# A change to a kernel

A Trainium2 kernel in raw Bass. Each change is traced through the code before it is run; then its result is given, and at the end why.

## The inputs

From the reference program:

~~~python
kernel_name = 'mk_adj_ffn_d2_adj_r2_6a599c'
~~~

The reference program's inputs, by name, type and shape:

~~~text
x: float32 [128, 128, 128]
adj: int32 [128, 128, 128]
L0_gnn_W: float32 [128, 128]
L0_gnn_a_1: float32 [128, 1]
L0_gnn_a_2: float32 [128, 1]
L0_gnn_a_12: float32 [128, 128]
L0_gnn_W_1: float32 [128, 128]
L0_gnn_W_2: float32 [128, 128]
L0_ffn_gate_w: float32 [128, 8]
L0_ffn_gate_b: float32 [8]
L0_ffn_w1: float32 [8, 128, 512]
L0_ffn_b1: float32 [8, 512]
L0_ffn_w2: float32 [8, 512, 128]
L0_ffn_b2: float32 [8, 128]
L1_gnn_W: float32 [128, 128]
L1_gnn_a: float32 [2, 128]
L1_gnn_bias: float32 [128]
L1_ffn_W_gat: float32 [128, 16]
L1_ffn_att_src: float32 [4, 4]
L1_ffn_att_dst: float32 [4, 4]
L1_ffn_b_gat: float32 [16]
L1_ffn_ln_gamma: float32 [16]
L1_ffn_ln_beta: float32 [16]
L1_ffn_W1: float32 [4, 128, 256]
L1_ffn_b1: float32 [4, 256]
L1_ffn_W2: float32 [4, 256, 128]
L1_ffn_b2: float32 [4, 128]
L1_ffn_edge_index: int32 [2, 524288]
~~~

## The kernel

This version passes the check below. Parts that the changes do not touch are left out, as marked.

~~~python
import math
from contextlib import ExitStack
import concourse.bass as bass
from concourse import mybir
ALU = mybir.AluOpType
ACT = mybir.ActivationFunctionType
F32 = mybir.dt.float32
BF16 = mybir.dt.bfloat16
I32 = mybir.dt.int32
U32 = mybir.dt.uint32
AX_X = mybir.AxisListType.X
P = 128
GRAPHS = NODES = FEAT = 128
PER = 4
GROUPS = GRAPHS // PER
WIDE = PER * FEAT
EPS = 1e-5
SLOPE = 0.2
TOKENS = GRAPHS * NODES
EXPERTS = 8
# ... lines 21 to 33 left out
FAN = 64
SEARCHES = 2 * NODES
HEADS = 4
TOP_EXPERTS = 4
GAT = HEADS * TOP_EXPERTS
ROW = GAT + HEADS
TAB = ROW + HEADS
WINDOW = 40
# ... lines 42 to 45 left out
UNIT = 4
UNITS = GRAPHS // UNIT
MATES = 2
PAIRS = UNIT // MATES
# ... lines 50 to 53 left out
SLOT = FEAT + 2
# ... lines 55 to 63 left out
def across(ap, n):
    return bass.AP(ap.tensor, 0, [[0, P], [1, n]])
def live(n, total=GROUPS):
    return not isinstance(n, int) or 0 <= n < total
def normalise(act, out, x, rstd, shift, g):
    for u in range(PER):
        b = g * PER + u
        last = act.activation(out[:, u, :], x[:, bass.ds(b, 1), :].rearrange("p o f -> p (o f)"), ACT.Identity,
                              bias=shift[:, bass.ds(b, 1)], scale=rstd[:, bass.ds(b, 1)])
# ... lines 73 to 76 left out
        last = dve.bn_stats(stats[:, bass.ds(q, 1), :].rearrange("p o s -> p (o s)"), x[:, bass.ds(q, 1), :].rearrange("p o f -> p (o f)"))
    return last
class Norm:
    def __init__(self, sem, tag, stats, scratch, rstd, shift, before=None):
# ... lines 81 to 86 left out
        self.stats, self.scratch, self.rstd, self.shift = stats, scratch, rstd, shift
    def dve_before_root(self, dve):
# ... lines 89 to 96 left out
        dve.scalar_tensor_tensor(s[:, 2, :], s[:, 0, :], 1.0 / FEAT, s[:, 1, :], ALU.mult, ALU.add).then_inc(self.made, 1)
# ... lines 98 to 102 left out
    def dve_behind_root(self, dve):
        s, t = self.scratch, self.stats
        dve.wait_ge(self.rooted, self.turn + 1)
        dve.reciprocal(self.rstd[:, :], s[:, 1, :]).then_inc(self.made, 1)
        dve.tensor_tensor(s[:, 0, :], t[:, :, 1], t[:, :, 4], ALU.add).then_inc(self.made, 1)
        dve.wait_ge(self.made, self.steps + 7)
        dve.scalar_tensor_tensor(self.shift[:, :], s[:, 0, :], -0.5, self.rstd[:, :], ALU.mult, ALU.mult).then_inc(self.done, 1)
class Attention:
    def __init__(self, sem, layer, x, masked, stats, rstd, shift, ident, w, view, small, banks, masked_s, key_made):
        def s(name):
            return sem(f"g{layer}_{name}")
        self.first = layer == 0
        self.x, self.masked, self.stats, self.rstd, self.shift, self.ident, self.w = x, masked, stats, rstd, shift, ident, w
# ... lines 116 to 129 stand in the diff
        self.scored, self.low_s, self.score_s, self.below_s, self.exped, self.probs_turned, self.probsT_s, self.out_s = map(
            s, ("scored", "low", "score", "below", "exped", "probs_turned", "probsT", "out"))
        self.shared, self.held, self.under_s, self.grown_s, self.elu, self.updated, self.stats_s = map(
            s, ("shared", "held", "under", "grown", "elu", "updated", "stats"))
        self.masked_s = masked_s
    def act_step(self, act, n, u):
            m, b, a, f = n - 1, n + 2, n + 3, n + 4
            if live(n):
                act.wait_ge(self.probs_turned, n + 1)
                ge(act, self.out_s, n)
                act.activation(self.probsT[:, :, :], self.b_probsT[:, :, :], ACT.Copy).then_inc(self.probsT_s, 1)
            if live(b):
                act.wait_ge(self.scored, b + 1)
                ge(act, self.score_s, b)
                act.activation(self.low[:, :, :], self.b_score[:, :, :], ACT.Copy, scale=SLOPE).then_inc(self.low_s, 1)
            if live(m) and self.first:
                act.wait_ge(self.held, m + 1)
                act.activation(self.under[:, :, :], self.out[:, :, :], ACT.Relu, scale=-1.0).then_inc(self.under_s, 1)
# ... lines 148 to 154 stand in the diff
                act.activation(self.featT[:, (u + 3) % 2, :, :], self.b_featT[:, :, :], ACT.Copy).then_inc(self.featT_s, 1)
            if live(m) and self.first:
                act.wait_ge(self.under_s, m + 1)
                ge(act, self.updated, m)
                act.activation(self.grown[:, :, :], self.under[:, :, :], ACT.Exp, scale=-1.0).then_inc(self.grown_s, 1)
            if live(f):
                ge(act, self.turned, f - 1)
                normalise(act, self.feat[:, (u + 4) % 2, :, :], self.x, self.rstd, self.shift, f).then_inc(self.normed, 1)
            if live(b):
                act.wait_ge(self.below_s, b + 1)
                ge(act, self.probs_turned, b - 1)
                for v in range(PER):
                    last = act.activation(self.probs[:, (u + 2) % 2, v, :], self.score[:, (u + 2) % 2, v, :], ACT.Exp,
                                          bias=self.below[:, (u + 2) % 2, v:v + 1])
                last.then_inc(self.exped, 1)
            if live(a) and self.first:
                act.wait_ge(self.asked, a + 1)
                ge(act, self.scored, a - 1)
                act.activation(self.queries[:, (u + 3) % 2, :, :], self.b_queries[:, :, :], ACT.Identity, bias=self.w["key_side"]).then_inc(self.queries_s, 1)
    def pe_step(self, pe, n, u, first=None, middle=None):
            w = self.w
            b, a = n + 2, n + 3
            if live(n):
# ... lines 178 to 181 left out
                for v in range(PER):
                    last = pe.transpose(self.b_probsT[:, v, :], self.probs[:, u % 2, v, :], self.ident)
                last.then_inc(self.probs_turned, 1)
            if live(b):
                f = self.featT[:, (u + 2) % 2, :, :]
                ge(pe, self.score_s, b)
                if self.first:
                    pe.wait_ge(self.masked_s, b + 1)
                pe.matmul(self.b_score[:, :, :], w["fill"], self.masked[:, bass.ds(b * PER, PER), :], start=True, stop=False)
                if self.first:
                    pe.wait_ge(self.queries_s, b + 1)
                else:
                    pe.wait_ge(self.featT_s, b + 1)
                    pe.matmul(self.b_score[:, :, :], w["key_side"], f, start=False, stop=False)
                for v in range(PER):
                    if self.first:
                        pe.matmul(self.b_score[:, v, :], self.queries[:, (u + 2) % 2, v, :], f[:, v, :], start=False, stop=False)
                    last = pe.matmul(self.b_score[:, v, :], f[:, v, :], w["query_side"], start=False, stop=(v == PER - 1))
                last.then_inc(self.scored, 1)
            if live(a):
# ... lines 202 to 205 left out
                for v in range(PER):
                    last = pe.transpose(self.b_featT[:, v, :], self.feat[:, (u + 3) % 2, v, :], self.ident)
                last.then_inc(self.turned, 1)
            if live(n):
                pe.wait_ge(self.probsT_s, n + 1)
# ... lines 211 to 218 stand in the diff
            if live(a):
                f = self.featT[:, (u + 3) % 2, :, :]
                pe.wait_ge(self.featT_s, a + 1)
                if self.first:
                    ge(pe, self.queries_s, a)
                    pe.matmul(self.b_queries[:, :, :], w["bilinear"], f, start=True, stop=True).then_inc(self.asked, 1)
                ge(pe, self.right_s, a)
                for v in range(PER):
                    last = pe.matmul(self.b_right[:, v, :, :], f[:, v, :], w["other"], start=True, stop=True)
                last.then_inc(self.righted, 1)
    def dve_held(self, dve, m):
# ... lines 230 to 244 stand in the diff
            return
        dve.wait_ge(self.low_s, b + 1)
        ge(dve, self.exped, b - 1)
        dve.tensor_tensor(self.score[:, b % 2, :, :], self.b_score[:, :, :], self.low[:, :, :], ALU.max).then_inc(self.score_s, 1)
        dve.wait_ge(self.score_s, b + 1)
        dve.tensor_reduce(self.below[:, b % 2, :], self.score[:, b % 2, :, :], AX_X, ALU.max, negate=True).then_inc(self.below_s, 1)
    def dve_biased(self, dve, a):
        if not live(a):
# ... lines 253 to 259 stand in the diff
            return
        mine = self.x[:, m * PER:(m + 1) * PER, :]
        if self.first:
            dve.wait_ge(self.grown_s, m + 1)
            dve.scalar_tensor_tensor(self.out[:, :, :], self.grown[:, :, :], -1.0, self.out[:, :, :], ALU.add, ALU.max).then_inc(self.elu, 1)
# ... lines 265 to 268 left out
class Gate:
    def __init__(self, sem, x, norms, chunk, ident, weight, bias, feat, featT, b_featT, b_out, into):
        self.normed, self.turned, self.featT_s, self.projected, self.kept = (
            sem(f"gate_{n}") for n in ("normed", "turned", "featT", "projected", "kept"))
        self.x, self.norms, self.chunk, self.ident, self.weight, self.bias, self.into = x, norms, chunk, ident, weight, bias, into
        self.feat, self.featT, self.b_featT, self.b_out = feat, featT, b_featT, b_out
    def act_normalise(self, act, g, rstd, shift):
        act.wait_ge(self.norms[g // self.chunk].done, self.norms[g // self.chunk].turn + 1)
        ge(act, self.turned, g - 1)
        normalise(act, self.feat[:, g % 2, :, :], self.x, rstd, shift, g).then_inc(self.normed, 1)
    def pe_turn(self, pe, g):
        pe.wait_ge(self.normed, g + 1)
        ge(pe, self.featT_s, g)
        for v in range(PER):
            last = pe.transpose(self.b_featT[:, v, :], self.feat[:, g % 2, v, :], self.ident)
        last.then_inc(self.turned, 1)
    def act_copy(self, act, g):
        act.wait_ge(self.turned, g + 1)
        ge(act, self.projected, g)
        act.activation(self.featT[:, :, :], self.b_featT[:, :, :], ACT.Copy).then_inc(self.featT_s, 1)
# ... lines 289 to 294 left out
    def dve_keep(self, dve, g):
        dve.wait_ge(self.projected, g + 1)
        at = g % self.chunk * PER
        dve.tensor_tensor(self.into[:, at:at + PER, :], self.b_out[:, :, :], self.bias.unsqueeze(1).to_broadcast([P, PER, EXPERTS]),
                          ALU.add).then_inc(self.kept, 1)
class Projection:
    def __init__(self, sem, tag, x, rstd, shift, ident, weight, cols, into, view, banks, lo=0, turned_in=(0, 1), put_in=(2, 3)):
        self.feat, self.featT = view(lo, 2, PER, FEAT), view(lo + 1024, 2, PER, NODES)
        self.b_featT, self.b_out = ([banks[:, k, :].rearrange("p (v i) -> p v i", v=PER) for k in pair] for pair in (turned_in, put_in))
        self.ahead = len(set(turned_in))
        self.normed, self.turned, self.featT_s, self.projected, self.kept = (
            sem(f"{tag}_{n}") for n in ("normed", "turned", "featT", "projected", "kept"))
        self.x, self.rstd, self.shift, self.ident, self.weight, self.cols, self.into = x, rstd, shift, ident, weight, cols, into
    def act_step(self, act, n, u):
            a, f = n + 1, n + 2
            if live(a):
                act.wait_ge(self.turned, a + 1)
                ge(act, self.projected, a - 1)
                act.activation(self.featT[:, (u + 1) % 2, :, :], self.b_featT[(u + 1) % 2][:, :, :], ACT.Copy).then_inc(self.featT_s, 1)
            if live(f):
                ge(act, self.turned, f - 1)
                normalise(act, self.feat[:, u % 2, :, :], self.x, self.rstd, self.shift, f).then_inc(self.normed, 1)
    def pe_step(self, pe, n, u):
            a = n + 1
            if live(a):
                pe.wait_ge(self.normed, a + 1)
                ge(pe, self.featT_s, a - self.ahead + 1)
                for v in range(PER):
                    last = pe.transpose(self.b_featT[(u + 1) % 2][:, v, :], self.feat[:, (u + 1) % 2, v, :], self.ident)
                last.then_inc(self.turned, 1)
            if live(n):
                pe.wait_ge(self.featT_s, n + 1)
                ge(pe, self.kept, n - self.ahead + 1)
                for v in range(PER):
                    last = pe.matmul(self.b_out[u % 2][:, v, 0:self.cols], self.featT[:, u % 2, v, :], self.weight, start=True, stop=True)
                last.then_inc(self.projected, 1)
    def dve(self, dve, n):
        dve.wait_ge(self.projected, n + 1)
        dve.tensor_scalar(self.into[:, n * PER:(n + 1) * PER, :], self.b_out[n % 2][:, :, 0:self.cols], 1.0, None, ALU.mult).then_inc(self.kept, 1)
def front(nc, sem, a, x, stats, scratch, rstd, shift, masked, tab, W, fills, ident, ones, upto, row_id, wanted, counted, found,
          keys_dram, slots_dram, rows_dram, edges_dram, ids_dram, table_dram):
    with ExitStack() as ctx:
        def sb(name, shape, dt=F32):
            return ctx.enter_context(nc.sbuf_tensor(name, shape, dt))
# ... lines 339 to 343 left out
        row_ids, counts, coarse = sb("row_ids", [P, SEARCHES], U32), sb("counts", [P, SEARCHES]), sb("coarse", [P, FAN])
# ... lines 345 to 347 left out
        att_small = sb("att_small", [P, 16])
        gate_w, gate_b = sb("gate_w", [P, EXPERTS]), sb("gate_b", [P, EXPERTS])
        gat_w, att, att_part = sb("gat_w", [P, TAB]), sb("att", [P, 2, GAT]), sb("att_part", [P, 2, GAT])
        b1, b2 = sb("b1", [P, 2, HC]), sb("b2", [1, 2, FEAT])
        banks = ctx.enter_context(nc.psum_tensor("banks", [P, 8, 512], F32))
        def view(lo, *shape):
            flat = arena[:, lo:lo + math.prod(shape)]
            names = "abcde"[:len(shape)]
            return flat.rearrange(f"p ({' '.join(names)}) -> p {' '.join(names)}", **dict(zip(names, shape)))
        edges_in, x_in, gate_in, gat_in, gat_made, key_made, shifted_ids, part_taken = (
            sem(n) for n in ("edges_in", "x_in", "gate_in", "gat_in", "gat_made", "key_made", "shifted_ids", "part_taken"))
        zeroed, slots_clear, cleared, masked_s = (sem(n) for n in ("zeroed", "slots_clear", "cleared", "masked"))
        adj_in = [sem(f"adj_in{c}") for c in range(ADJ_SLOTS)]
        made, half_ready, turned, copied, sorted_s, keys_out, ids_s, ids_out = (
            sem(f"sort_{n}") for n in ("step", "half_ready", "turned", "copied", "sorted", "keys_out", "ids", "ids_out"))
        norms = [Norm(sem, "gnn0", stats, scratch, rstd, shift)]
# ... lines 364 to 373 stand in the diff
        PROJECTED = {12 + g + g // GATED: g for g in range(GROUPS)}
        LAST_OF = [12 + (c + 1) * GATED - 1 + c for c in range(CHUNKS)]
        x0_norms = []
        for c in range(CHUNKS):
            cols = slice(c * ROWS, (c + 1) * ROWS)
            x0_norms.append(Norm(sem, "x0", stats[:, cols, :], scratch[:, :, cols], rstd[:, cols], shift[:, cols], x0_norms[-1] if c else None))
# ... lines 380 to 384 left out
        sent_feat = view(10792, 2, PER, SLOT)
        logits, resets = view(11832, ROWS, EXPERTS), view(12088, EXPERTS, ROWS + 1)
# ... lines 387 to 389 left out
        grown, work = of(row_ids[:, :].bitcast(F32), 0, ROWS, EXPERTS), of(counts[:, :], 0, ROWS, EXPERTS)
        ahead = of(spare, 1536, EXPERTS, ROWS + 1)
        b_place = banks[:, 1, 128:128 + ROWS * EXPERTS].rearrange("p (e n) -> p e n", e=EXPERTS)
        gate = Gate(sem, x, x0_norms, GATED, ident, gate_w[:, :], gate_b[:, :], of(spare, 0, 2, PER, FEAT), of(spare, 1024, PER, NODES),
                    banks[:, 4, :].rearrange("p (v i) -> p v i", v=PER), banks[:, 1, 0:PER * EXPERTS].rearrange("p (v e) -> p v e", v=PER), logits)
# ... lines 395 to 401 stand in the diff
            gat_norms.append(Norm(sem, "gat", stats[:, cols, :], scratch[:, :, cols], rstd[:, cols], shift[:, cols], gat_norms[-1] if c else None))
        gnn1_norms = []
        for c in range(GROUPS // CHUNK):
            cols = slice(c * CHUNK * PER, (c + 1) * CHUNK * PER)
            gnn1_norms.append(Norm(sem, "gnn1", stats[:, cols, :], scratch[:, :, cols], rstd[:, cols], shift[:, cols], gnn1_norms[-1] if c else None))
# ... lines 407 to 410 left out
        w1, w2 = view(0, 2, HIDDEN), view(1024, 2, HC, FEAT)
        RING = 5
        rows = [view(7168 + k * PER * SLOT, PER, SLOT) for k in range(RING)]
        rowsT, hid, res = view(9768, 2, WIDE), view(2048, 2, HC, WIDE), view(6144, 2, PER, FEAT)
        b_rowsT = banks[:, 0, :].rearrange("p (r i) -> p r i", r=PER)
        b_hid, b_res = banks[:, 1:4, :], banks[:, 4:6, :].rearrange("p u (r i) -> p u r i", r=PER)
        w_in, res_out = ((sem(f"x0_{n}_even"), sem(f"x0_{n}_odd")) for n in ("w", "out"))
        rows_in = [sem(f"x0_rows{k}") for k in range(RING)]
        rows_turned, rowsT_s, hid_mm, hid_s, res_mm, res_s = (sem(f"x0_{n}") for n in ("turned", "rowsT", "hid_mm", "hid", "res_mm", "res"))
# ... lines 420 to 426 stand in the diff
            free = from_to["sorted"][1]
            def part_of(lo, *shape):
                names = "abcd"[:len(shape)]
                return free[:, lo:lo + math.prod(shape)].rearrange(f"p ({' '.join(names)}) -> p {' '.join(names)}", **dict(zip(names, shape)))
# ... lines 431 to 433 left out
            return (hot_node, hot_graph, part_of(lo, 3 * P), part_of(lo + 3 * P, 3 * P).bitcast(I32), part_of(lo + 6 * P, 2, FAN),
                    part_of(lo + 7 * P, 2, FAN).bitcast(I32))
        held, whole, below = (adjacent[:, c, 0:2 * P].bitcast(F32) for c in range(3))
        held_v = held.rearrange("p (q m) -> p q m", m=MATES)
# ... lines 438 to 444 stand in the diff
        HALVED = 4
        THERE_AFTER = {0: -1, 1: 3, 2: 9, 3: 15, 4: 22, 5: 29, 6: 35}
        BACK_AFTER = {0: -1, 1: 3, 2: 9, 3: 15, 4: 23, 5: 30, 6: 36}
        from_to = {}
        block = ctx.enter_context(nc.Block())
        REPEAT = 16
        key, spread_a, spread_b = (view(k * COLS, COLS).bitcast(I32) for k in range(3))
        KEY_PARTS = ((spread_a, 2 * MATES * NODES * (UNITS - 1) << LOG_NODES), (spread_b, 2 * NODES << 6),
# ... lines 453 to 455 left out
        def clear(sp, table, done):
            flat = table.rearrange("(p r) d -> p (r d)", p=P)
            width = math.gcd(flat.shape[1], CLEAR)
            for c in range(clears(table)):
                part = flat[:, c * CLEAR * REPEAT:min((c + 1) * CLEAR * REPEAT, flat.shape[1])].rearrange("p (r w) -> p r w", w=width)
                sp.dma_start(part, zeros[:, 0:width].unsqueeze(1).to_broadcast(list(part.shape))).then_inc(done, 16)
        @block.vector
        def _(dve):
# ... lines 464 to 469 left out
            def link(ins):
                step(ins)
                join()
# ... lines 473 to 484 left out
            def sort():
# ... lines 486 to 497 left out
                for k in range(LOG_COLS, LOG_EDGES + 1):
                    if k > LOG_COLS:
                        for h in (0, 1):
                            cols = slice(h * HALF, (h + 1) * HALF)
# ... lines 502 to 519 left out
                    for h in (0, 1):
                        cols = slice(h * HALF, (h + 1) * HALF)
# ... lines 522 to 548 left out
            dve.wait_ge(edges_in, 32)
            source, target = ping[:, :].bitcast(I32), pong[:, :].bitcast(I32)
            link(dve.tensor_scalar(key, target, 2 * NODES - 1, LOG_NODES + 1, ALU.bitwise_and, ALU.logical_shift_left))
            for c, (part, mask) in enumerate(KEY_PARTS):
                dve.wait_ge(shifted_ids, c + 1)
# ... lines 554 to 559 stand in the diff
            dve.tensor_reduce(gat_w[:, GAT:TAB], att_part[:, :, :].rearrange("p a (h e) -> p (a h) e", h=HEADS), AX_X, ALU.add).then_inc(gat_made, 1)
            dve.wait_ge(x_in, 16)
            for g in range(GROUPS):
                bn(dve, stats, x, g).then_inc(first_stats, 1)
            dve.wait_ge(first_stats, GROUPS)
# ... lines 565 to 572 left out
            def wide(ap):
                return ap.unsqueeze(2).to_broadcast([P, ROWS, EXPERTS])
            def choose(c):
# ... lines 576 to 579 left out
                link2(dve.scalar_tensor_tensor(L, work[:, :, :], 0.0, order[:, :].unsqueeze(1).to_broadcast([P, ROWS, EXPERTS]), ALU.is_equal, ALU.mult))
# ... lines 581 to 587 left out
            def place(c):
                cols = slice(c * ROWS, (c + 1) * ROWS)
                dve.wait_ge(exped, c + 1)
                link2(dve.tensor_reduce(prob[:, :], grown[:, :, :], AX_X, ALU.add))
                link2(dve.reciprocal(prob[:, :], prob[:, :]))
# ... lines 593 to 606 left out
            for n in range(-2, LAST_OF[-1] + 3):
# ... lines 608 to 617 left out
                att0.dve_held(dve, n - 1)
                att0.dve_scores(dve, n + 2)
# ... lines 620 to 623 left out
                att0.dve_updated(dve, n - 1)
                if n >= GATED and n % GATED == 0 and n <= GROUPS:
                    dve.wait_ge(att0.stats_s, n)
# ... lines 627 to 629 left out
            def combine(n):
                dve.wait_ge(came[n % 2], 16 * (n // 2 + 1))
                mine = x[:, n * PER:(n + 1) * PER, :]
                dve.tensor_tensor(mine, mine, got[:, n % 2, :, :], ALU.add).then_inc(added, 1)
                dve.wait_ge(added, n + 1)
                bn(dve, stats, x, n).then_inc(got_stats, 1)
            for _ in sorter:
# ... lines 637 to 642 stand in the diff
            link(dve.tensor_copy(coarse[:, :], table[:, 0:COLS:FAN]))
            step(dve.tensor_scalar(part_i[:, 0, :], coarse[:, :].bitcast(I32), LOG_NODES, MATES - 1, ALU.logical_shift_right, ALU.bitwise_and))
            step(dve.tensor_scalar(part_i[:, 1, :], coarse[:, :].bitcast(I32), LOG_NODES + 7, 8 * NODES - MATES, ALU.logical_shift_right, ALU.bitwise_and))
            join()
            link(dve.tensor_tensor(part_i[:, 1, :], part_i[:, 1, :], part_i[:, 0, :], ALU.bitwise_or))
            link(dve.tensor_scalar(part_i[:, 0, :], coarse[:, :].bitcast(I32), LOG_NODES + 1, NODES - 1, ALU.logical_shift_right, ALU.bitwise_and))
# ... lines 649 to 651 left out
            for c in range(FAN // BATCH):
                ge(dve, counted_s, c - 1)
                cols = slice(c * BATCH, (c + 1) * BATCH)
                dve.tensor_tensor(hot_node[:, c % 2, :, :], span[:, 0:P].unsqueeze(1).to_broadcast([P, BATCH, P]),
                                  part[:, 0, cols].unsqueeze(2).to_broadcast([P, BATCH, P]), ALU.is_equal).then_inc(hot, 1)
                dve.tensor_tensor(hot_graph[:, c % 2, :, :], span[:, P:3 * P].unsqueeze(1).to_broadcast([P, BATCH, 2 * P]),
                                  part[:, 1, cols].unsqueeze(2).to_broadcast([P, BATCH, 2 * P]), ALU.is_equal).then_inc(hot, 1)
                combine(joined)
                joined += 1
            dve.wait_ge(counted_s, FAN // BATCH)
            dve.tensor_copy(held[:, :], b_held).then_inc(rank, 1)
            dve.wait_ge(summed, 2)
            rows_f = found[:, 1, :]
            below_0, below_1 = below[:, 0:P], below[:, P:2 * P]
            link(dve.tensor_copy(whole[:, 0:P], b_whole))
            link(dve.tensor_tensor_scan(below_0, ones[:, 0:1].to_broadcast([P, P]), whole[:, 0:P], 0.0, ALU.mult, ALU.add))
            link(dve.tensor_tensor(below_0, below_0, whole[:, 0:P], ALU.subtract))
# ... lines 669 to 678 left out
            def search():
                n = searched[0]
                searched[0] += 1
                cols = slice(n * SEARCH, (n + 1) * SEARCH)
                dve.wait_ge(fetched_s[n % FETCHED], 16 * SEARCH * (n // FETCHED + 1))
                dve.tensor_tensor(before[:, :, :], fetched[:, n % FETCHED, :, :],
                                  wanted[:, cols].unsqueeze(2).to_broadcast([P, SEARCH, FAN]), ALU.is_lt).then_inc(compared, 1)
# ... lines 686 to 688 left out
            for n in range(-3, GROUPS + 1):
                att1.dve_held(dve, n - 1)
                att1.dve_scores(dve, n + 2)
                att1.dve_biased(dve, n + 3)
                att1.dve_updated(dve, n - 1)
# ... lines 694 to 702 left out
                if n >= CHUNK and n % CHUNK == 0:
                    dve.wait_ge(att1.stats_s, n)
# ... lines 705 to 707 left out
                if n >= LAG:
                    gat.dve(dve, n - LAG)
# ... lines 710 to 720 left out
            for n in range(GROUPS + 1 - LAG, GROUPS):
                gat.dve(dve, n)
                if n % 4 == 3 and searched[0] < SEARCHES // SEARCH:
                    search()
            while searched[0] < SEARCHES // SEARCH:
                search()
            dve.scalar_tensor_tensor(found[:, 0, :], rows_f, float(FAN), counts[:, :], ALU.mult, ALU.add)
        @block.sync
        def _(sp):
            sp.dma_start(ping[:, :].bitcast(I32), a["edges"][0, :].rearrange("(p f) -> p f", p=P)).then_inc(edges_in, 16)
            sp.dma_start(pong[:, :].bitcast(I32), a["edges"][1, :].rearrange("(p f) -> p f", p=P)).then_inc(edges_in, 16)
            sp.dma_start(gat_w[:, 0:GAT], a["gat_w"]).then_inc(gat_in, 16)
# ... lines 733 to 735 left out
            sp.dma_start(gate_b[:, :], across(a["gate_b"], EXPERTS)).then_inc(gate_in, 16)
            for c in range(GROUPS):
                ge(sp, masked_s, c - ADJ_SLOTS + 1)
# ... lines 739 to 752 left out
            for n in range(GROUPS):
                ge(sp, added, n - 1)
                sp.dma_start(got[:, n % 2, :, :], tokens_v[:, n * PER:(n + 1) * PER, :]).then_inc(came[n % 2], 16)
# ... lines 756 to 762 left out
            table_v = table_dram.rearrange("(b i) c -> i b c", i=NODES)
            for c in range(GROUPS // CHUNK):
                cols = slice(c * CHUNK * PER, (c + 1) * CHUNK * PER)
                sp.wait_ge(gat.kept, (c + 1) * CHUNK)
                sp.dma_start(table_v[:, cols, :], tab[:, cols, :]).then_inc(tabled, 16)
            sp.wait_ge(tabled, 16 * (GROUPS // CHUNK))
        @block.tensor
        def _(pe):
            def there_or_back(n):
                pe.wait_ge(half_ready, n + 1)
                for k in range(4):
                    ge(pe, copied, 4 * n + k - 1)
                    for v in range(PER):
                        blk = n % 2 * BLOCKS // 2 + k * PER + v
                        last = pe.transpose(banks[:, 6 + k % 2, v * P:(v + 1) * P], from_to[n][0][:, blk * P:(blk + 1) * P], ident)
# ... lines 778 to 782 left out
            for n in range(-3, LAST_OF[-1] + 2):
# ... lines 784 to 791 left out
                att0.pe_step(pe, n, n % 4, first, middle)
# ... lines 793 to 797 left out
                if n - 1 in LAST_OF:
# ... lines 799 to 801 left out
                    pe.matmul(b_place[:, :, :], ones[:, :], ahead[:, :, 0:ROWS], start=False, stop=True).then_inc(ranked, 1)
            def turn_rows(m):
                pe.wait_ge(rows_in[m % RING], 16 * (m // RING + 1))
                ge(pe, rowsT_s, m)
                for r in range(PER):
                    last = pe.transpose(b_rowsT[:, r, :], rows[m % RING][:, r, 0:FEAT], ident)
# ... lines 808 to 816 left out
            def results(n):
# ... lines 818 to 820 left out
                pe.matmul(b_res[:, n % 2, :, :], ones[0:1, :], b2[:, e % 2, :].unsqueeze(1).to_broadcast([1, PER, FEAT]), start=True, stop=False)
# ... lines 822 to 845 left out
            for c in range(FAN):
                pe.wait_ge(hot, c // BATCH * 2 + 2)
                last = pe.matmul(b_held, hot_node[:, c // BATCH % 2, c % BATCH, :], hot_graph[:, c // BATCH % 2, c % BATCH, :],
                                 start=(c == 0), stop=(c == FAN - 1))
# ... lines 850 to 852 left out
            for to, by in ((b_upto, upto), (b_whole, ones)):
# ... lines 854 to 857 left out
            for n in range(-3, GROUPS + LAG):
                att1.pe_step(pe, n, n % 4)
                gat.pe_step(pe, n - LAG, n % 4)
        @block.scalar
        def _(act):
            def there_or_back(n):
                for k in range(4):
                    at = n % 2 * HALF + k * 512
                    act.wait_ge(turned, 4 * n + k + 1)
                    act.activation(from_to[n][1][:, at:at + 512], banks[:, 6 + k % 2, :], ACT.Copy).then_inc(copied, 1)
# ... lines 868 to 871 left out
            for c, (column, shift_by, bias) in enumerate(((pong, LOG_NODES, 0), (pong, 6, 0), (pong, 16, 0), (ping, LOG_NODES, NODE_BIT))):
                ge(act, part_taken, c - 1)
                act.activation(KEY_PARTS[c][0], column[:, :].bitcast(I32), ACT.Copy, bias=float(bias << shift_by),
# ... lines 875 to 877 left out
            def send_rows(g):
                if g >= 2:
                    act.wait_ge(sent[g % 2], 16 * PER * (g // 2))
                normalise(act, sent_feat[:, g % 2, :, 0:FEAT], x, rstd, shift, g)
                if g % GATED == 0:
                    act.wait_ge(routed, g // GATED + 1)
                act.activation(sent_feat[:, g % 2, :, FEAT:SLOT], mark[:, g * PER:(g + 1) * PER, :], ACT.Copy).then_inc(sent_normed, 1)
            act.wait_ge(masked_s, GROUPS)
            for n in range(-4, LAST_OF[-1] + 3):
                if n in PROJECTED:
                    gate.act_copy(act, PROJECTED[n])
                att0.act_step(act, n, n % 4)
# ... lines 890 to 893 left out
                for c in range(CHUNKS):
                    if n == LAST_OF[c] + 1:
                        act.wait_ge(less, c + 1)
                        act.activation(grown[:, :, :], work[:, :, :], ACT.Exp).then_inc(exped, 1)
# ... lines 898 to 901 left out
            def copy_rows(m):
                act.wait_ge(rows_turned, m + 1)
                ge(act, hid_mm, (m - 1) * HC)
                act.activation(rowsT[:, m % 2, :], b_rowsT[:, :, :].rearrange("p r i -> p (r i)"), ACT.Copy).then_inc(rowsT_s, 1)
                if m >= 4:
                    act.wait_ge(res_out[m % 2], 16 * PER * ((m - 4) // 2 + 1))
                act.activation(token_of[:, m % 4, :].unsqueeze(2), rows[m % RING][:, :, FEAT:FEAT + 1], ACT.Copy, bias=float(NO_TOKEN), scale=-1.0).then_inc(token_s, 1)
            def grow(n):
# ... lines 910 to 912 left out
                for c in range(HC):
                    at = n * HC + c
                    act.wait_ge(hid_mm, at + 1)
                    act.activation(hid[:, n % 2, c, :], b_hid[:, at % 3, :], ACT.Relu, bias=b1[:, e % 2, c:c + 1]).then_inc(hid_s, 1)
# ... lines 917 to 952 left out
        def _(pool):
            pool.memset(zeros[:, :], 0.0).then_inc(zeroed, 1)
            flat = masked[:, :, :].rearrange("p b j -> p (b j)")
            for c in range(GROUPS):
                pool.wait_ge(adj_in[c % ADJ_SLOTS], 16 * (c // ADJ_SLOTS + 1))
                pool.tensor_scalar(flat[:, c * WIDE:(c + 1) * WIDE], adjacent[:, c % ADJ_SLOTS, :], 0, None, ALU.is_le).then_inc(masked_s, 1)
            pool.iota(order_i[:, :], [[-1, EXPERTS]], base=EXPERTS, channel_multiplier=0).then_inc(ordered, 1)
            pool.iota(mark_i[:, :], [[-NODES, GRAPHS]], base=NO_TOKEN, channel_multiplier=-1).then_inc(ordered, 1)
# ... lines 961 to 965 left out
            def load(e):
# ... lines 967 to 969 left out
                pool.dma_start(b2[:, h, :], bass.AP(a["b2"].tensor, e * FEAT, [[0, 1], [1, FEAT]])).then_inc(w_in[h], 16)
            pool.wait_ge(slots_clear, clears(slots_dram) * 16)
            for n in range(GROUPS):
                if n == GROUPS - GATED:
                    pool.wait_ge(att0.out_s, GROUPS)
# ... lines 975 to 994 left out
            for n in range(SEARCHES // SEARCH):
                ge(pool, looked, n - FETCHED + 1)
                for c in range(SEARCH):
                    q = n * SEARCH + c
                    pool.indirect_dma_start(fetched[:, n % FETCHED, c, :], None, keys_dram,
                                            bass.IndirectOffsetOnAxis(row_ids[:, q:q + 1], 0)).then_inc(fetched_s[n % FETCHED], 16)
def edges_and_experts1(nc, sem, a, x, rstd, shift, node, found, counted, source_ids, row_id, table_dram, edges_dram, out, ident, ones):
    E = TOP_EXPERTS
    SPAN = UNIT * NODES
    ROOT_GUESS = float(0x5F3759DF)
    with ExitStack() as ctx:
        def sb(name, shape, dt=F32):
            return ctx.enter_context(nc.sbuf_tensor(name, shape, dt))
        def ps(name, shape):
            return ctx.enter_context(nc.psum_tensor(name, shape, F32))
# ... lines 1010 to 1026 left out
        msg, got, sums, adv = sb("win_msg", [P, UNIT, WINDOW, GAT]), sb("win_got", [P, UNIT, GAT]), sb("win_sums", [P, UNIT, HEADS]), sb("win_adv", [P, PAIRS])
# ... lines 1028 to 1037 left out
        b_next, b_featT, b_hid, b_res = ps("b_next", [P, 512]), ps("x1_b_featT", [P, UNIT, P]), ps("x1_b_hid", [P, 2, SPAN]), ps("x1_b_res", [P, E, UNIT, FEAT])
# ... lines 1039 to 1065 left out
        def _(dve):
            made = [0]
            def link(ins, mark=None):
                ins.then_inc(prepared, 1)
                made[0] += 1
                dve.wait_ge(prepared, made[0])
                marks[mark] = made[0]
# ... lines 1073 to 1172 left out
            def turn(came, unit, theirs, after):
# ... lines 1174 to 1247 left out
                FACES = [P, UNIT, E, E]
                other, own = s4[:, :, :].unsqueeze(2).to_broadcast(FACES), s4[:, :, :].unsqueeze(3).to_broadcast(FACES)
                step(dve.tensor_tensor(equals[:, :, :, :], other, own, ALU.is_equal))
                step(dve.tensor_tensor(ahead[:, :, :, :], other, own, ALU.is_gt))
# ... lines 1252 to 1254 left out
                then(dve.tensor_tensor(equals[:, :, :, :], equals[:, :, :, :], earlier[:, :, :].unsqueeze(1).to_broadcast(FACES), ALU.mult))
# ... lines 1256 to 1260 left out
                then(dve.reciprocal(first[:, :], first[:, :]))
# ... lines 1262 to 1288 left out
        def _(pool):
            pool.affine_select(out=column_end[:, :], in_=ones[:, :], compare_op=ALU.is_ge, fill=0.0, base=-(P - 1),
# ... lines 1291 to 1293 left out
            pool.affine_select(out=beside[:, :], in_=beside[:, :], compare_op=ALU.not_equal, fill=1.0, base=-1,
                               pattern=[[-1, P]], channel_multiplier=1).then_inc(drawn, 1)
            pool.affine_select(out=corner[:, :], in_=column_end[:, :], compare_op=ALU.is_ge, fill=0.0, base=0,
# ... lines 1297 to 1331 left out
        def _(sp):
            for u in (0, 1):
                sp.dma_start(ids[:, u, :], ids_v[u]).then_inc(ids_in[u], 16)
            sp.dma_start(last_node[:, :], bass.AP(table_dram.tensor, (TOKENS - 1) * TAB, [[0, P], [1, TAB]])).then_inc(consts_in, 16)
            for to, of in ((gat_b, "gat_b"), (gamma, "gamma"), (beta, "beta")):
                sp.dma_start(to[:, :], across(a[of], GAT)).then_inc(consts_in, 16)
# ... lines 1338 to 1353 left out
        def _(act):
            for to, of in ((w1[:, :, :], a["w1b"]), (b1[:, :], a["b1b"]), (w2[:, :, :], a["w2b"]),
                           (b2[:, :, :].rearrange("p e d -> p (e d)"), across(a["b2b"], E * FEAT))):
# ... lines 1357 to 1364 left out
            def turn(mine, before):
                for v in range(UNIT):
                    b = mine * UNIT + v
                    last = act.activation(feat[:, v, :], x[:, bass.ds(b, 1), :].rearrange("p o f -> p (o f)"), ACT.Identity,
                                          bias=shift[:, bass.ds(b, 1)], scale=rstd[:, bass.ds(b, 1)])
                last.then_inc(normed, 1)
                take(act, turned, 1)
                act.activation(featT[:, :], b_featT[:, :, :].rearrange("p v i -> p (v i)"), ACT.Copy).then_inc(featT_s, 1)
                take(act, hid_free, 1)
                for c in range(E * HC1):
                    act.wait_ge(hid_mm, c + 1)
                    act.activation(hid[:, c, :], b_hid[:, c % 2, :], ACT.Gelu, bias=b1[:, c:c + 1]).then_inc(hid_s, 1)
# ... lines 1377 to 1392 left out
        def _(pe):
# ... lines 1394 to 1400 left out
            pe.transpose(b_most, most[:, :].to_broadcast([P, P]), ident).then_inc(shifted, 1)
            pe.wait_ge(prepared, marks["due"])
            pe.matmul(b_due, ones[:, :], due[:, :], start=True, stop=True).then_inc(spread, 1)
            pe.wait_ge(prepared, marks["plan"])
            for c in range(4):
                last = pe.transpose(b_plan[:, c, :], plan_f[:, c:c + 1].to_broadcast([P, P]), ident)
            last.then_inc(turned_plan, 1)
            pe.wait_ge(weights_in, 64)
            def turn():
                take(pe, normed, 1)
                for v in range(UNIT):
                    last = pe.transpose(b_featT[:, v, :], feat[:, v, :], ident)
# ... lines 1413 to 1420 left out
                for e in range(E):
                    pe.matmul(b_res[:, e, :, :], ones[0:1, :], b2[0:1, e, :].unsqueeze(1).to_broadcast([1, UNIT, FEAT]), start=True, stop=False)
# ... lines 1423 to 1433 left out
def build(nc, a, out):
    keys_dram = nc.dram_tensor("keys", (EDGES // FAN, FAN), F32).ap()
    slots_dram = nc.dram_tensor("slots", (EXPERTS * CAPACITY, SLOT), F32).ap()
    rows_dram = nc.dram_tensor("token_results", (TOKENS, FEAT), F32).ap()
    table_dram = nc.dram_tensor("node_table", (TOKENS, TAB), F32).ap()
    ids_dram = nc.dram_tensor("edge_sources", (P + 4 * PART // COLS, COLS), U32).ap()
    edges_dram = nc.dram_tensor("edge_table", (BLOCKS_MAX * BLOCK, ROW), F32).ap()
    with ExitStack() as top:
# ... lines 1442 to 1450 left out
        def keep(name, shape, dt=F32):
            return top.enter_context(nc.sbuf_tensor(name, shape, dt))
        x = keep("x", [P, GRAPHS, FEAT])
        stats = keep("stats", [P, GRAPHS, 6])
        rstd = keep("rstd", [P, GRAPHS])
        shift = keep("shift", [P, GRAPHS])
        scratch = keep("scratch", [P, 3, P])
        ident = keep("ident", [P, P])
        ones = keep("ones", [P, P])
# ... lines 1460 to 1464 left out
        fills = keep("fills", [P, 2, P], BF16)
        W = {n: keep(n, [P, k]) for n, k in (("bilinear", P), ("key_col", 1), ("query_row0", P), ("both0", 2 * P),
                                             ("query_row1", P), ("key_row1", P), ("other1", P), ("bias1", P))}
        with ExitStack() as ctx:
            def sb(name, shape, dt=F32):
                return ctx.enter_context(nc.sbuf_tensor(name, shape, dt))
            w0T, a12, cols0, w1, cols1 = sb("w0T", [P, P]), sb("a12", [P, P]), sb("cols0", [P, 2]), sb("w1g", [P, P]), sb("cols1", [P, 2])
            m1 = sb("m1", [P, P])
            vec = sb("vec", [P, 4])
            ps = ctx.enter_context(nc.psum_tensor("setup_ps", [P, 2, 512], F32))
            loaded, drawn, prod, made, keyed = sem("loaded"), sem("drawn"), sem("setup_product"), sem("setup_step"), sem("setup_keyed")
            block = ctx.enter_context(nc.Block())
# ... lines 1477 to 1483 stand in the diff
                pool.memset(ident[:, :], 0.0).then_inc(drawn, 1)
                pool.memset(ones[:, :], 1.0).then_inc(drawn, 1)
                pool.iota(row_id[:, :], [[0, 1]], base=0, channel_multiplier=1).then_inc(drawn, 1)
                for c in range(2 * MATES):
                    pool.iota(wanted[:, c * ALL_PAIRS:(c + 1) * ALL_PAIRS].bitcast(I32), [[MATES * NODES, ALL_PAIRS]], base=c // 2,
                              channel_multiplier=MATES).then_inc(drawn, 1)
                pool.wait_ge(drawn, 7)
                pool.affine_select(out=ident[:, :], in_=ident[:, :], compare_op=ALU.not_equal, fill=1.0, base=0,
                                   pattern=[[-1, P]], channel_multiplier=1).then_inc(drawn, 1)
                pool.affine_select(out=upto[:, :], in_=ones[:, :], compare_op=ALU.is_ge, fill=0.0, base=0,
# ... lines 1494 to 1504 left out
            def _(dve):
# ... lines 1506 to 1514 left out
                dve.tensor_copy(W["key_col"][:, :], vec[:, 0:1])
                dve.tensor_copy(W["query_row0"][:, :], vec[:, 1:2].to_broadcast([P, P]))
                dve.tensor_copy(W["query_row1"][:, :], vec[:, 2:3].to_broadcast([P, P]))
                dve.tensor_copy(W["key_row1"][:, :], vec[:, 3:4].to_broadcast([P, P]))
                dve.wait_ge(drawn, 8)
                for layer, fill in enumerate((-9e15, -1e12)):
                    dve.tensor_scalar(fills[:, layer, :], ident[:, :], fill / SLOPE, None, ALU.mult)
                dve.wait_ge(prod, 4)
                dve.tensor_copy(W["bilinear"][:, :], ps[:, 1, 0:P])
        masked = keep("masked", [P, GRAPHS, NODES], BF16)
        tab = masked[:, :, :].rearrange("p b j -> p (b j)").bitcast(F32)[:, 0:GRAPHS * TAB].rearrange("p (n c) -> p n c", c=TAB)
        front(nc, sem, a, x, stats, scratch, rstd, shift, masked, tab, W, fills, ident[:, :], ones, upto, row_id[:, :], wanted, counted[:, :], found,
              keys_dram, slots_dram, rows_dram, edges_dram, ids_dram, table_dram)
        renew_semaphores()
        edges_and_experts1(nc, sem, a, x, rstd, shift, tab, found, counted[:, :], ids_dram, row_id[:, :], table_dram, edges_dram, out, ident[:, :], ones)
_OUTS = [((GRAPHS, NODES, FEAT), "float32")]
def kernel(**inputs):
# ... lines 1532 to 1537 left out
    laid = {
# ... lines 1539 to 1544 left out
        "gnn0_w1": i["L0_gnn_W_1"],
        "gnn0_w2": i["L0_gnn_W_2"],
        "gnn1_w": i["L1_gnn_W"],
        "gnn1_wT": i["L1_gnn_W"].T,
        "gnn1_aT": i["L1_gnn_a"].T,
        "gnn1_bias": i["L1_gnn_bias"],
# ... lines 1551 to 1554 left out
        "w2": i["L0_ffn_w2"].reshape(EXPERTS, hc, P, FEAT).transpose(0, 2, 1, 3),
        "b2": i["L0_ffn_b2"],
        "gat_w": i["L1_ffn_W_gat"],
# ... lines 1558 to 1563 left out
        "w2b": i["L1_ffn_W2"].reshape(TOP_EXPERTS, hc1, P, FEAT).transpose(2, 0, 1, 3).reshape(P, -1, FEAT),
# ... lines 1565 to 1573 left out
    out = nc.dram_tensor("out_dram", (NODES, GRAPHS, FEAT), _mybir.dt.from_np(_np.dtype(dtype)), kind="ExternalOutput").ap()
# ... lines 1575 to 1577 left out
~~~

## The check

Each version is built for the chip and then run in the instruction-level simulator with its race detector on. The run must end, and the outputs must be finite and agree with the reference within bounds. A version can fail by a data race, a semaphore race, a deadlock, NaN or inf, wrong values, a read of memory that it has not written, or a refusal by the build. The simulator fills memory that was never written with NaN and refuses most reads of bytes that still belong to an earlier tile.

## Change 1, to the kernel above

~~~diff
--- before.py
+++ after.py
@@ -116,14 +116,17 @@
         self.sides = 2 if self.first else 1
         self.feat, self.featT = view(0, 2, PER, FEAT), view(1024, 2, PER, NODES)
         self.deep = 3 if self.first else 4
-        self.right = view(2048, self.deep, PER, self.sides, FEAT)
-        self.queries = view(5120, 2, PER, NODES)
-        self.low, self.score = view(6144, PER, NODES), view(6656, 2, PER, NODES)
-        self.probs, self.probsT = view(7680, 2, PER, NODES), view(8704, PER, NODES)
-        self.out, self.under, self.grown = view(9216, PER, FEAT), view(9728, PER, FEAT), view(10240, PER, FEAT)
+        self.columns = self.sides * FEAT + 1
+        self.right = view(2048, self.deep, PER, self.columns)
+        self.near = slice((self.sides - 1) * FEAT, self.columns)
+        self.queries = view(5136, 2, PER, NODES)
+        self.low, self.score = view(6160, PER, NODES), view(6672, 2, PER, NODES)
+        self.probs, self.probsT = view(7696, 2, PER, NODES), view(8720, PER, NODES)
+        self.out, self.under, self.grown = view(9232, PER, FEAT), view(9744, PER, FEAT), view(10256, PER, FEAT)
         self.below, self.share = small[:, 0:2 * PER].rearrange("p (u v) -> p u v", u=2), small[:, 2 * PER:3 * PER]
-        self.b_featT, self.b_queries, self.b_probsT, self.b_score, self.b_near, self.b_sum = (
-            banks[:, k, :].rearrange("p (v i) -> p v i", v=PER) for k in (0, 0, 4, 5, 6, 7))
+        self.b_featT, self.b_queries, self.b_probsT, self.b_score = (
+            banks[:, k, :].rearrange("p (v i) -> p v i", v=PER) for k in (0, 0, 4, 5))
+        self.b_near = banks[:, 6:8, :].rearrange("p b (w i) -> p (b w) i", w=2)
         self.b_right = banks[:, 2:2 + self.sides, :].rearrange("p b i -> p (b i)").rearrange("p (v s i) -> p v s i", v=PER, s=self.sides)
         self.normed, self.turned, self.featT_s, self.asked, self.queries_s, self.righted, self.right_s = map(
             s, ("normed", "turned", "featT", "asked", "queries", "righted", "right"))
@@ -148,7 +151,7 @@
             if live(b) and self.first:
                 act.wait_ge(self.righted, b + 1)
                 ge(act, self.held, b - 2)
-                act.activation(self.right[:, b % self.deep, :, :, :], self.b_right[:, :, :, :], ACT.Copy).then_inc(self.right_s, 1)
+                act.activation(self.right[:, b % self.deep, :, 0:2 * FEAT], self.b_right.rearrange("p v s i -> p v (s i)"), ACT.Copy).then_inc(self.right_s, 1)
             if live(a):
                 act.wait_ge(self.turned, a + 1)
                 ge(act, self.scored, a - 1)
@@ -211,8 +214,7 @@
                 pe.wait_ge(self.right_s, n + 1)
                 ge(pe, self.held if self.first else self.updated, n)
                 for v in range(PER):
-                    pe.matmul(self.b_sum[:, 0, v:v + 1], self.probsT[:, v, :], w["ones"], start=True, stop=True)
-                    last = pe.matmul(self.b_near[:, v, :], self.probsT[:, v, :], self.right[:, n % self.deep, v, 0, :], start=True, stop=True)
+                    last = pe.matmul(self.b_near[:, v, 0:FEAT + 1], self.probsT[:, v, :], self.right[:, n % self.deep, v, self.near], start=True, stop=True)
                 last.then_inc(self.out_s, 1)
             if middle:
                 middle()
@@ -230,15 +232,15 @@
         if not live(m):
             return
         dve.wait_ge(self.out_s, m + 1)
-        dve.reciprocal(self.share[:, :], self.b_sum[:, 0, 0:PER]).then_inc(self.shared, 1)
+        dve.reciprocal(self.share[:, :].unsqueeze(2), self.b_near[:, :, FEAT:FEAT + 1]).then_inc(self.shared, 1)
         dve.wait_ge(self.shared, m + 1)
         for v in range(PER):
             if self.first:
-                last = dve.scalar_tensor_tensor(self.out[:, v, :], self.b_near[:, v, :], self.share[:, v:v + 1], self.right[:, m % self.deep, v, 1, :],
+                last = dve.scalar_tensor_tensor(self.out[:, v, :], self.b_near[:, v, 0:FEAT], self.share[:, v:v + 1], self.right[:, m % self.deep, v, 0:FEAT],
                                                 ALU.mult, ALU.add)
             else:
                 q = self.x[:, m * PER + v, :]
-                last = dve.scalar_tensor_tensor(q, self.b_near[:, v, :], self.share[:, v:v + 1], q, ALU.mult, ALU.add)
+                last = dve.scalar_tensor_tensor(q, self.b_near[:, v, 0:FEAT], self.share[:, v:v + 1], q, ALU.mult, ALU.add)
         last.then_inc(self.held if self.first else self.updated, 1)
     def dve_scores(self, dve, b):
         if not live(b):
@@ -253,7 +255,7 @@
             return
         dve.wait_ge(self.righted, a + 1)
         ge(dve, self.out_s, a - 3)
-        dve.tensor_tensor(self.right[:, a % 4, :, 0, :], self.b_right[:, :, 0, :],
+        dve.tensor_tensor(self.right[:, a % 4, :, 0:FEAT], self.b_right[:, :, 0, :],
                           self.w["bias"].unsqueeze(1).to_broadcast([P, PER, FEAT]), ALU.add).then_inc(self.right_s, 1)
     def dve_updated(self, dve, m):
         if not live(m):
@@ -364,10 +366,10 @@
         first_stats = sem("first_stats")
         att0 = Attention(sem, 0, x, masked, stats, rstd, shift, ident,
                          {"bilinear": W["bilinear"][:, :], "key_side": W["key_col"][:, :], "query_side": W["query_row0"][:, :],
-                          "other": W["both0"][:, :], "fill": fills[:, 0, :], "ones": ones[:, 0:1]}, view, att_small, banks, masked_s, key_made)
+                          "other": W["both0"][:, :], "fill": fills[:, 0, :]}, view, att_small, banks, masked_s, key_made)
         att1 = Attention(sem, 1, x, masked, stats, rstd, shift, ident,
                          {"key_side": W["key_row1"][:, :], "query_side": W["query_row1"][:, :],
-                          "bias": W["bias1"][:, :], "other": W["other1"][:, :], "fill": fills[:, 1, :], "ones": ones[:, 0:1]},
+                          "bias": W["bias1"][:, :], "other": W["other1"][:, :], "fill": fills[:, 1, :]},
                          view, att_small, banks, masked_s, key_made)
         GATED = 8
         CHUNKS, ROWS = GROUPS // GATED, GATED * PER
@@ -395,7 +397,7 @@
         route, less, exped, chosen_s, ranked, placed, ordered, routed = (sem(f"route_{n}") for n in (
             "step", "less", "exp", "chosen", "ranked", "placed", "order", "done"))
         LAG, CHUNK = 12, GROUPS // 4
-        gat = Projection(sem, "gat", x, rstd, shift, ident, gat_w[:, :], TAB, tab, view, banks, 4096, (1, 1), (3, 3))
+        gat = Projection(sem, "gat", x, rstd, shift, ident, gat_w[:, :], TAB, tab, view, banks, 4112, (1, 1), (3, 3))
         gat_norms = []
         for c in range(GROUPS // CHUNK):
             cols = slice(c * CHUNK * PER, (c + 1) * CHUNK * PER)
@@ -420,7 +422,7 @@
         slots_v = slots_dram.rearrange("(k p r) d -> k p r d", p=P, r=PER)
         tokens_v = rows_dram.rearrange("(b i) d -> i b d", i=NODES)
         token_s, marked, unwritten = sem("x0_token"), sem("marked"), sem("unwritten")
-        got = view(9216, 2, PER, FEAT)
+        got = view(9232, 2, PER, FEAT)
         came, added, got_stats = (sem("got_even"), sem("got_odd")), sem("got_added"), sem("got_stats")
         BATCH, SEARCH, FETCHED = 8, 8, 4
         def rank_views():
@@ -438,7 +440,7 @@
         b_held, b_upto, b_whole = banks[:, 0, 0:2 * P], banks[:, 1, 0:P], banks[:, 2, 0:P]
         span_s, rank, hot, counted_s, summed, ranked_s = (sem(f"rank_{n}") for n in ("span", "step", "hot", "counted", "summed", "done"))
         flat_adj = adjacent[:, :, :].rearrange("p c f -> p (c f)").bitcast(F32)
-        fetched = view(10240, FETCHED, SEARCH, FAN)
+        fetched = view(10256, FETCHED, SEARCH, FAN)
         before = flat_adj[:, 0:SEARCH * FAN].rearrange("p (c f) -> p c f", c=SEARCH)
         fetched_s, compared, looked = [sem(f"fetched{u}") for u in range(FETCHED)], sem("compared"), sem("looked")
         HALF, LEVELS, BLOCKS = COLS // 2, LOG_EDGES - LOG_COLS, COLS // P
@@ -554,6 +556,7 @@
                 link(dve.scalar_tensor_tensor(key, part, mask, key, ALU.bitwise_and, ALU.bitwise_or))
                 dve.sem_inc(part_taken, 1)
             link(dve.scalar_tensor_tensor(source, source, NODE_BIT - 1, key, ALU.bitwise_and, ALU.bitwise_or))
+            link(dve.memset(att0.right[:, :, :, 2 * FEAT:2 * FEAT + 1], 1.0))
             dve.wait_ge(gat_in, 32)
             dve.tensor_tensor(att_part[:, :, :], att[:, :, :], gat_w[:, 0:GAT].unsqueeze(1).to_broadcast([P, 2, GAT]), ALU.mult).then_inc(gat_made, 1)
             dve.wait_ge(gat_made, 1)
@@ -637,6 +640,8 @@
                 pass
             joined = 0
             dve.sem_inc(sorted_s, 1)
+            dve.wait_ge(added, 1)
+            link(dve.memset(att1.right[:, :, :, FEAT:FEAT + 1], 1.0))
             table, tiles = from_to["sorted"]
             hot_node, hot_graph, span, span_i, part, part_i = rank_views()
             tiles_u = tiles[:, :].bitcast(U32)
@@ -1477,7 +1482,7 @@
             @block.sync
             def _(sp):
                 for to, of in ((w0T, a["gnn0_wT"]), (a12, a["gnn0_a12"]), (cols0, a["gnn0_a"]), (w1, a["gnn1_w"]), (cols1, a["gnn1_aT"]),
-                               (W["both0"][:, 0:P], a["gnn0_w2"]), (W["both0"][:, P:2 * P], a["gnn0_w1"]), (W["other1"], a["gnn1_wT"]), (W["bias1"], across(a["gnn1_bias"], P))):
+                               (W["both0"][:, 0:P], a["gnn0_w1"]), (W["both0"][:, P:2 * P], a["gnn0_w2"]), (W["other1"], a["gnn1_wT"]), (W["bias1"], across(a["gnn1_bias"], P))):
                     sp.dma_start(to[:, :], of).then_inc(loaded, 16)
             @block.gpsimd
             def _(pool):
~~~

### Trace

1. The hunks, in order.
 - Attention buffers: `right` becomes `view(2048, deep, PER, columns)` with 257 columns (att0) or 129 (att1); `near` is a column slice; later views move by 16; `b_near` spans banks 6 and 7; `b_sum` is dropped.
 - `act_step`: the copy into `right` writes columns 0:256.
 - `pe_step`: one 129-column matmul per v replaces a sum matmul and a 128-column matmul.
 - `dve_held`: the reciprocal reads column 128 of `b_near`; the added operand is now `right` 0:128.
 - `dve_biased`: writes 0:128.
 - The weights lose `"ones"`; `gat` moves to 4112, `got` to 9232, `fetched` to 10256.
 - DVE gains a memset of att0's ones column, and later `dve.wait_ge(added, 1)` with a memset of att1's ones column.
 - The two loads into `both0` change places.

2. Arena sums, in fp32 elements. att0 `right` is 3*4*257 = 3084, ending at 5132, below `queries` at 5136. `queries` ends at 6160, `low` at 6672, `score` at 7696, `probs` at 8720, `probsT` at 9232, `out` at 9744, `under` at 10256, `grown` at 10768. `sent_feat = view(10792, ...)` starts above that. att1 `right` is 4*4*129 = 2064, ending at 4112, where `gat` starts; its `feat` ends at 5136 and `featT` at 6160, where `low` starts. att1 asks for no queries. `got` is 1024 and ends at 10256, where `fetched` starts and runs 2048 to 12304. `resets = view(12088, EXPERTS, ROWS + 1)` is 8*33 = 264 and ends at 12352, so the arena holds at least that. No overlap appears among the neighbours of one phase.

3. Is the meaning of the two halves kept? `both0` 0:128 is now `gnn0_w1` and 128:256 is `gnn0_w2`. For att0, `near` is slice(128, 257): the w2 half, formerly side 0, plus the ones column at 256. The DVE adds `right[..., 0:FEAT]`, the w1 half, formerly side 1. For att1 `near` is slice(0, 129): the only half plus column 128. Probabilities times a column of ones gives the row sum, landing at output column 128, which is what the reciprocal reads. The values agree.

4. Are the new PSUM accesses legal? `"p b (w i) -> p (b w) i", w=2` gives i = 256, so v = 0, 1 sit in bank 6 at columns 0 and 256, and v = 2, 3 in bank 7. Each output is 129 fp32 within one bank, as the Trainium skill's PSUM page requires of a matmul. Each matmul has `start=True, stop=True`; clearing the bank's bits again does no harm, since that page says bits are cleared and not data, and nothing accumulates later. The reciprocal's operands are [P, 4, 1] on both sides, and each STT has one PSUM tensor input.

5. Do PE and DVE, or the sort's transposes, meet in banks 6 and 7? PE waits `held` (or `updated`) >= n before overwriting, and that increment follows the last STT, which follows the reciprocal through `shared`. `there_or_back` uses `banks[:, 6 + k % 2, ...]`. The old near matmuls filled bank 6 and the old sums wrote bank 7, in the same loop and between the same waits, so each bank's writer and last reader are bounded by the same semaphores. The exact hooks placing these transposes are left out; the printed lines add no new bank.

6. Does att0's memset destroy live bytes? `at = n % 2 * HALF + k * 512` with k < 4 makes HALF 2048 and COLS 4096, so `key` is 0..4096 and `spread_a` is 4096..8192. The memset touches 2048..5132. It follows `link(dve.scalar_tensor_tensor(source, source, NODE_BIT - 1, key, ...))`; `link` does `step` then `join`, the latter's body not being printed. Every part was consumed in the loop behind `shifted_ids`. The last reader of `key` precedes the memset on the same engine. ACT's `right` copies write only 0:256, so the ones survive all three slots. PE's first read comes after `right_s`, which depends on features normalised from the DVE's later statistics, so the column is written first. This one closes.

7. The second memset: its bytes, 2048..4112, lie inside `hid = view(2048, 2, HC, WIDE)`. The added wait is evidently meant to order it behind the expert phase. Who raises `added`? The only printed increment is in `combine`:
 `dve.tensor_tensor(mine, mine, got[:, n % 2, :, :], ALU.add).then_inc(added, 1)`
 and it is followed by `dve.wait_ge(added, n + 1)`. SP only waits on it: `ge(sp, added, n - 1)`.

8. When does the DVE reach the first `combine`? Its order after the change is: `for _ in sorter: pass`, `joined = 0`, `dve.sem_inc(sorted_s, 1)`, `dve.wait_ge(added, 1)`, the memset, `table, tiles = ...`, the rank preparations, then `for c in range(FAN // BATCH):` whose body ends in `combine(joined)`, `joined += 1`. The first trip calls `combine(0)`, raising `added` from 0 to 1. That is below the wait on the same instruction stream.

9. Could an earlier call have raised it? `combine` is defined immediately before the sorter is drained, with all lines from there to the new wait printed. `joined` starts at 0 afterwards, and `combine(0)` waits for `added >= 1` as its own count; with 32 groups each combined once, an earlier call would add group 0 twice. The semaphore is its own, `sem("got_added")`. Some omitted lines could in principle increment it, but the `n + 1` count in `combine` and SP's `n - 1` on slot reuse both fit one increment per group and no other.

10. Values at the stall: `added` = 0, wanted 1. SP can load `got` for n = 0 and n = 1 since `ge(sp, added, n - 1)` asks for at most 0 there; for n = 2 it asks for `added >= 1` and stops too. PE later waits `hot`, which only the DVE raises below the blocked line. The DVE waits for an increment that only its own later instruction makes, so no engine can free it.

11. Remaining places. `dve_biased` on slot a % 4 still waits `out_s >= a - 3`, so the occupant a - 4 is read. ACT's wait `held >= b - 2` covers slot b % 3 with occupant b - 3. The moved `got` still overlaps the `rows` ring and `rowsT` as the old one did, with the SP waits in front left out; that phase is stopped anyway.

12. Weighing: the layout, halves, ones columns and banks come out consistent. The self-wait on `added` is certain on every schedule, and it stops the DVE before the att1 memset could touch `hid`. The forecast is a hang at `dve.wait_ge(added, 1)`.

Verdict before the run: it deadlocks (chance of passing: 3 in 100).

### Result

The version deadlocked.

~~~text
DeadlockException: Deadlock detected!
simulate(): machine quiescent with 48 timeline(s) still parked — deadlock:
  core 0 I-11413: parked on SemWait { wait: SyncWait { sync_type: semaphore, id: 201, ant_name: Some("norm_step_gnn1"), wait_mode: sem_ge_imm, wait_value: Some(5), wait_reg: None }, receive_overhead_ns: 8 }
  core 0 I-13411: parked on SemWait { wait: SyncWait { sync_type: semaphore, id: 235, ant_name: Some("rank_done"), wait_mode: sem_ge_imm, wait_value: Some(1), wait_reg: None }, receive_overhead_ns: 8 }
  core 0 I-2119: parked on SemWait { wait: SyncWait { sync_type: semaphore, id: 228, ant_name: Some("got_added"), wait_mode: sem_ge_imm, wait_value: Some(1), wait_reg: None }, receive_overhead_ns: 7 }
  core 0 I-3559: parked on SemWait { wait: SyncWait { sync_type: semaphore, id: 228, ant_name: Some("got_added"), wait_mode: sem_ge_imm, wait_value: Some(1), wait_reg: None }, receive_overhead_ns: 0 }
[cut]
~~~

## Trying a fix

Steps 7 to 10 found it. In the cut message, I-2119 and I-3559 both want `got_added` >= 1; I-13411 (`rank_done`) and I-11413 (`norm_step_gnn1`, 5) wait for later work. The memset needs to stand behind `combine` and ahead of `dve_biased`, with no wait on `added`.

~~~diff
--- before.py
+++ after.py
@@ -641,6 +641,4 @@
             joined = 0
             dve.sem_inc(sorted_s, 1)
-            dve.wait_ge(added, 1)
-            link(dve.memset(att1.right[:, :, :, FEAT:FEAT + 1], 1.0))
             table, tiles = from_to["sorted"]
             hot_node, hot_graph, span, span_i, part, part_i = rank_views()
@@ -692,4 +690,5 @@
                 dve.tensor_reduce(counts[:, cols], before[:, :, :], AX_X, ALU.add).then_inc(looked, 1)
                 dve.wait_ge(looked, n + 1)
+            link(dve.memset(att1.right[:, :, :, FEAT:FEAT + 1], 1.0))
             for n in range(-3, GROUPS + 1):
                 att1.dve_held(dve, n - 1)
~~~

The DVE now reaches `combine(0)` without waiting for itself. The memset follows at least eight combines, whose `came` waits likely order it behind the last use of `hid`, and precedes the first `right_s` of `att1`, so PE finds the ones. The risks are the left-out guard in front of the `got` loads, the omitted bodies of `step` and `join`, and a fault of the moved views in phases the stall hid. These look smaller than the cured fault. Chance of passing: 84 in 100.

The patched version passed the check.

The run confirms that the stall is gone and that the build and race detector accept the new place; the patched version was not run on a chip. It cures the fault by moving the memset and dropping the self-wait, and keeps the rest of the change. The order behind `hid` rests on left-out SP waits, as the try guessed. The line after the batch loop, also behind eight `combine` calls, looks like another place in the printed code.

## Why change 1 failed

The rule comes from the code: a wait cannot be met by an increment that stands below it on the same queue, and the only printed one for `added` is in `combine`. Before the change the column of ones was `ones[:, 0:1]`, outside the arena, so nothing had to be written over `hid` ahead of `dve_biased`.

A chip would hang too, though not run there: the Trainium skill's hang page lists unsatisfiable semaphore waits as a cause, and each engine has its own single instruction stream.

The trace in hindsight. The forecast was right, and by the real cause: steps 8 and 10 hold, and the run bears them out.

Step 9 rested partly on left-out lines for other increments of `added`; the message confirms there were none in time. Step 5 left the sort hooks' placing open, step 6 the body of `join`, and step 11 the SP waits. The pass of the patched version, which keeps the layout, the swapped halves and both ones columns, closes these for the simulator only. The trace named no second fault, and the runs showed none.

To carry over. When a wait is added, find the instruction that raises the semaphore to that value. Check that it does not stand below the wait in the same engine's stream, and that, if it stands on another engine, nothing it depends on stands below the wait.
